# A change to a kernel

A Trainium2 kernel in raw Bass. Each change is traced through the code before it is run; then its result is given, and at the end why.

## The inputs

From the reference program:

~~~python
kernel_name = 'mk_dlrm_tower_d1_rec_r8_8f63c8'
~~~

The reference program's inputs, by name, type and shape:

~~~text
r_dense_features: float32 [2048, 128]
ids: int32 [2048, 26]
tbl_0: float32 [1250, 128]
tbl_1: float32 [1000, 128]
tbl_2: float32 [1250, 128]
tbl_3: float32 [12500, 128]
tbl_4: float32 [1250, 128]
tbl_5: float32 [1000, 128]
tbl_6: float32 [125000, 128]
tbl_7: float32 [1000, 128]
tbl_8: float32 [1250, 128]
tbl_9: float32 [1000, 128]
tbl_10: float32 [12500, 128]
tbl_11: float32 [1250, 128]
tbl_12: float32 [1250, 128]
tbl_13: float32 [1250, 128]
tbl_14: float32 [1250, 128]
tbl_15: float32 [1250, 128]
tbl_16: float32 [1250, 128]
tbl_17: float32 [1000, 128]
tbl_18: float32 [1250, 128]
tbl_19: float32 [1250, 128]
tbl_20: float32 [1000, 128]
tbl_21: float32 [1250, 128]
tbl_22: float32 [1000, 128]
tbl_23: float32 [12500, 128]
tbl_24: float32 [1000, 128]
tbl_25: float32 [1000, 128]
W_top1: float32 [607, 512]
b_top1: float32 [512]
W_top2: float32 [512, 256]
b_top2: float32 [256]
W_top3: float32 [256, 1]
~~~

## The kernel

This version passes the check below.

~~~python
from contextlib import ExitStack
import numpy as np
import concourse.bass as bass
from concourse import mybir
F32, F32R, I32 = mybir.dt.float32, mybir.dt.float32r, mybir.dt.int32
ALU = mybir.AluOpType
RELU, ABS = mybir.ActivationFunctionType.Relu, mybir.ActivationFunctionType.Abs
P = 128
BATCH, D, FEATURES = 2048, 128, 26
TILES = BATCH // P
PER_BLOCK = 4
BLOCKS = TILES // PER_BLOCK
LAST = BLOCKS - 1
COLS = PER_BLOCK * P
PER_HALF = 2
HALF_COLS = PER_HALF * P
VECTORS = FEATURES + 1
REACH = (VECTORS - 1) // 2
PAIRS = VECTORS * REACH
H1, H2 = 512, 256
LAYER1, LAYER2 = H1 // P, H2 // P
TABLE_ROWS = [1250, 1000, 1250, 12500, 1250, 1000, 125000, 1000, 1250, 1000, 12500, 1250, 1250, 1250, 1250, 1250, 1250,
              1000, 1250, 1250, 1000, 1250, 1000, 12500, 1000, 1000]
SLOT_FEATURES = [6, 3, 10, 23, 2, 4, 8, 11, 12, 13, 14, 15, 16, 18, 19, 21, 1, 5, 7, 9, 17, 20, 0, 22, 24, 25]
SLOT_VECTORS = [0] + [f + 1 for f in SLOT_FEATURES]
GATHERED = [18, 14, 16, 16]
MOST_GATHERED = max(GATHERED)
IN_BLOCK = [FEATURES - n for n in GATHERED]
BLOCK_OF = [m for m in range(BLOCKS) for _ in range(IN_BLOCK[m])]
LOOKS = len(BLOCK_OF)
FIRST_LOOK = [sum(IN_BLOCK[:m]) for m in range(BLOCKS + 1)]
SLOT_ORDER = [list(reversed(range(8))), [4, 5, 6, 7, 0, 1, 2, 3, 8, 9, 10, 11], list(reversed(range(10))), list(range(10))]
LOOK_SLOT = [slot for order in SLOT_ORDER for slot in order]
LOOK_FEATURE = [SLOT_FEATURES[GATHERED[m] + LOOK_SLOT[s]] for s, m in enumerate(BLOCK_OF)]
ROWS_K = 125
ROWS_SPRAY = ROWS_K - ROWS_K % 16
CHUNKS = [TABLE_ROWS[f] // ROWS_K for f in LOOK_FEATURE]
TABLE_PLACES = 4
HOT_PLACES = 20
ID_PLACES = 6
LOOK_PLACES = 17
SPLIT_AHEAD = 2
AGAIN = [m > 0 and s - FIRST_LOOK[m] < TABLE_PLACES for s, m in enumerate(BLOCK_OF)]
TABLE_PLACE = []
for s, m in enumerate(BLOCK_OF):
    TABLE_PLACE.append(s if s < TABLE_PLACES else TABLE_PLACE[2 * FIRST_LOOK[m] - 1 - s if AGAIN[s] else s - TABLE_PLACES])
HIGH, LOW = range(2)
GROUPS = [[4, 4, 4, 3, 3], [4, 4, 3, 3], [4, 4, 4, 4], [4, 4, 4, 4]]
IN_QUAD = 4
QUADS = P // IN_QUAD
ROW_TILES = 2
AT_ONCE = 2
SQUARE = AT_ONCE * VECTORS
HALF_P = P // AT_ONCE
SPAN = P // IN_QUAD
LOADED = VECTORS + SPAN
PER_BANK = 8
FILLS = QUADS // PER_BANK
WRAPPED = VECTORS + REACH
F_PER_K = P // REACH
K_PAIRS = F_PER_K * REACH
K_TILES = 1 + PAIRS // K_PAIRS
PAIR_SLICES = K_TILES - 1
STORES = 2 * IN_QUAD
PAIR_LOADS = PAIR_SLICES * IN_QUAD
WEIGHT_LOADS = 7
SHORT_BANKS, LOOK_BANKS, OUT_BANKS = 3, 2, 2
ROW_COLS = {8: 0, 10: 16}
UNITS = [(m, 0, COLS) for m in range(LAST)] + [(LAST, 0, HALF_COLS), (LAST, HALF_COLS, HALF_COLS + P),
                                               (LAST, HALF_COLS + P, COLS)]
STORED = [(t, PER_HALF) for t in range(0, TILES - PER_HALF, PER_HALF)] + [(TILES - 2, 1), (TILES - 1, 1)]
OUTS = LAYER1 + LAYER2 + 1
FIRST, SECOND, THIRD = range(LAYER1), range(LAYER1, LAYER1 + LAYER2), LAYER1 + LAYER2
HALVES_AFTER = [[7, 6, 6, 5], [6, 5, 5, 4], [6, 5, 5, 4]]
OUTS_AFTER = [4, 6, 7, 7]
FIRST_MOVES = [6, 9, 8, 8]
PART_PAIRS = [(HIGH, HIGH), (HIGH, LOW), (LOW, HIGH)]
SPLIT_WEIGHTS = 2
SPLIT_BESIDE = 2
ACT_HOTS = [1, 2, 4, 5, 7]
LOOKS_BEFORE_TURN = 4
START_IDS_AHEAD = 5
DENSE_AFTER = 1
HIGH_BEFORE_TURN = 6
HIGH_PAIR = 6
def high_after(s):
    if s == HIGH_BEFORE_TURN - SPLIT_AHEAD or s == HIGH_PAIR + 1:
        return []
    return [s + SPLIT_AHEAD, s + SPLIT_AHEAD + 1] if s == HIGH_PAIR else [s + SPLIT_AHEAD]
def group_slots(t, g):
    sizes = GROUPS[t // PER_BLOCK]
    first = sum(sizes[:g])
    return range(first, first + sizes[g])
def n_groups(t):
    return len(GROUPS[t // PER_BLOCK])
def groups_by(t):
    return sum(n_groups(i) for i in range(t + 1))
def evens_by(t):
    return sum((n_groups(i) + 1) // 2 for i in range(t + 1))
def odds_by(t):
    return sum(n_groups(i) // 2 for i in range(t + 1))
def turn_use(t, g):
    return groups_by(t - 1) + t * FILLS + g
def fill_use(t, b):
    return groups_by(t) + t * FILLS + b
def gathered_by(t, g):
    return sum(len(group_slots(i, g)) for i in range(t % ROW_TILES, t + 1, ROW_TILES) if g < n_groups(i))
def halves(s):
    c = CHUNKS[s]
    return [range(c // 2), range(c // 2, c)]
def splits_by(s):
    return AGAIN[:s + 1].count(False)
def loads_by(s):
    return sum(TABLE_PLACE[i] == TABLE_PLACE[s] and not AGAIN[i] for i in range(s + 1))
def look_place(s):
    m = BLOCK_OF[s]
    return (LOOK_PLACES - IN_BLOCK[m] if m % 2 == 0 else 0) + LOOK_SLOT[s]
def block_before(s):
    return next((BLOCK_OF[i] for i in reversed(range(FIRST_LOOK[BLOCK_OF[s]])) if look_place(i) == look_place(s)), None)
def chunks_before(s):
    return sum(CHUNKS[:s])
HALF_ENDS = [chunks_before(s) + part[-1] + 1 for s in range(LOOKS) for part in halves(s)]
def runs_of(s, h):
    part = halves(s)[h]
    place, n = (chunks_before(s) + part[0]) % HOT_PLACES, len(part)
    first = min(n, HOT_PLACES - place)
    return [run for run in ((part[0], first, place), (part[0] + first, n - first, 0)) if run[1]]
def by_act(half):
    s, h = divmod(half, 2)
    return h == 1 and s in ACT_HOTS
def hots_by_act(half):
    return sum(by_act(i) for i in range(half + 1))
def hots_by_dve(half):
    return half + 1 - hots_by_act(half)
def halves_beside(t, g):
    before = 2 * IN_BLOCK[0] + sum(HALVES_AFTER[i // PER_BLOCK][i % PER_BLOCK] for i in range(t - 1))
    beside = HALVES_AFTER[(t - 1) // PER_BLOCK][(t - 1) % PER_BLOCK]
    return before + 1 + (g - 1) * beside // (n_groups(t + ROW_TILES) - 2)
def free_places(half):
    if HALF_ENDS[half] <= HOT_PLACES:
        return 0
    last_read = HALF_ENDS[half] - 1 - HOT_PLACES
    return 1 + next(i for i, end in enumerate(HALF_ENDS) if last_read < end)
def look_steps(half):
    s, h = divmod(half, 2)
    part = list(halves(s)[h])
    return [("look", s, part[:2]), ("look", s, part[2:])]
def out_steps(v):
    return ([("product", v, i, k) for i in FIRST for k in range(K_TILES)]
            + [("product", v, i, k) for i in SECOND for k in range(LAYER1)] + [("third", v)])
def matmuls(step):
    return 2 * len(step[2]) if step[0] == "look" else 2
def merge(looks, outs, spread):
    at = [(spread * (i + 0.5) / len(looks), 0, i) for i in range(len(looks))]
    at += [((i + 0.5) / len(outs), 1, i) for i in range(len(outs))]
    return [(looks, outs)[which][i] for _, which, i in sorted(at)]
def work_after(t):
    m, u = divmod(t, PER_BLOCK)
    if m == LAST:
        half, one, two = out_steps(LAST), out_steps(LAST + 1), out_steps(LAST + 2)
        return [out_steps(LAST - 1)[:12], out_steps(LAST - 1)[12:-1], [],
                half[4:-1] + one[:2] + half[-1:] + one[2:-1] + two[:2] + one[-1:] + two[2:]][u]
    first = 2 * FIRST_LOOK[m + 1] + sum(HALVES_AFTER[m][:u])
    looks = [step for half in range(first, first + HALVES_AFTER[m][u]) for step in look_steps(half)]
    outs = out_steps(m - 1)[sum(OUTS_AFTER[:u]):sum(OUTS_AFTER[:u + 1])] if m > 0 else []
    if u == 0:
        return looks[:2 * SPLIT_BESIDE] + merge(looks[2 * SPLIT_BESIDE:], outs, 1.0)
    return merge(looks, outs, 0.8 if u == PER_BLOCK - 1 else 1.0)
def steps_after(t):
    ahead = [("turn", t + 1, g) for g in range(n_groups(t + 1))] if t + 1 < TILES else []
    m, u = divmod(t, PER_BLOCK)
    if m > 1 and u == 0:
        ahead = out_steps(m - 2)[-1:] + ahead
    if t == TILES - 2:
        ahead = ahead[:-1] + out_steps(LAST - 1)[-1:] + out_steps(LAST)[:4] + ahead[-1:]
    return ahead + work_after(t)
STEPS = [steps_after(t) for t in range(TILES)]
START = [step for half in range(2 * IN_BLOCK[0]) for step in look_steps(half)]
START[4 * LOOKS_BEFORE_TURN:4 * LOOKS_BEFORE_TURN] = [("turn", 0, g) for g in range(n_groups(0))]
def done_in(steps):
    ends = []
    for step in steps:
        if step[0] == "turn":
            ends.append(step)
        elif step[0] == "look" and step[2][-1] == CHUNKS[step[1]] - 1:
            ends.append(("look", step[1]))
        elif step[0] == "third":
            ends.append(("out", step[1], THIRD))
        elif step[0] == "product" and step[3] == (K_TILES if step[2] in FIRST else LAYER1) - 1:
            ends.append(("out", step[1], step[2]))
    return ends
ENDS = [done_in(steps) for steps in STEPS]
def looks_in(t):
    return [end[1] for end in ENDS[t] if end[0] == "look"]
def moves_by(t):
    return sum(len(move_parts(tile)) for tile in range(t + 1))
def move_parts(t):
    m, u = divmod(t, PER_BLOCK)
    return [(0, FIRST_MOVES[m]), (FIRST_MOVES[m], IN_BLOCK[m])] if u == 0 else [(0, IN_BLOCK[m])]
def out_number(v, i):
    return v * OUTS + i
def part_of(t):
    h = next(h for h, (first, tiles) in enumerate(STORED) if first <= t < first + tiles)
    return h, t - STORED[h][0]
def unit_parts(v):
    return [h for h, (first, _) in enumerate(STORED) if unit_of(first)[0] == v]
def unit_of(t):
    m, u = divmod(t, PER_BLOCK)
    v = next(v for v, (of, a, b) in enumerate(UNITS) if of == m and a <= u * P < b)
    return v, u - UNITS[v][1] // P
def unit_tiles(v):
    return (UNITS[v][2] - UNITS[v][1]) // P
def pair_rows():
    at = {}
    for a in range(VECTORS):
        for b in range(a + 1, VECTORS):
            at[a, b] = D + len(at)
    rows = []
    for f in range(VECTORS):
        for k in range(1, REACH + 1):
            pair = SLOT_VECTORS[f], SLOT_VECTORS[(f + k) % VECTORS]
            rows.append(at[min(pair), max(pair)])
    return rows
def build(nc, dense, ids, ids_by_feature, tables, W1, b1, W2, b2, W3, y):
    with ExitStack() as ctx:
        def sb(name, shape, dt=F32):
            return ctx.enter_context(nc.sbuf_tensor(name, shape, dt))
        def sem(name):
            return ctx.enter_context(nc.semaphore(name))
        def bank(name):
            return ctx.enter_context(nc.psum_tensor(name, [P, 512], F32))
        all_ids = sb("all_ids", [P, TILES, MOST_GATHERED], I32)
        spread_ids = sb("spread_ids", [P, ID_PLACES, COLS], I32)
        rows = sb("rows", [P, ROW_TILES, MOST_GATHERED, D])
        whole_table, low_table, high_table = [], [], []
        for i in range(TABLE_PLACES):
            shape = [P, max(CHUNKS[s] for s in range(LOOKS) if TABLE_PLACE[s] == i), D]
            with nc.sbuf_tensor(f"whole_table{i}", shape, F32) as whole:
                pass
            whole_table.append(whole)
            low_table.append(sb(f"low_table{i}", shape, F32R))
            high_table.append(sb(f"high_table{i}", shape, F32R))
        table_parts = [high_table, low_table]
        one_hot = sb("one_hot", [P, HOT_PLACES, COLS], F32R)
        chunk_row = {c: sb(f"chunk_row{c}", [P, c]) for c in sorted(set(CHUNKS))}
        identity = sb("identity", [P, P])
        ones = sb("ones", [P, 1])
        first_use = sb("first_use", [P, 1])
        looked_up = sb("looked_up", [P, LOOK_PLACES, COLS])
        all_combined = sb("all_combined", [P, P * VECTORS + LOADED - SQUARE])
        combined = all_combined[:, 0:P * VECTORS].rearrange("d (p v) -> d p v", v=VECTORS)
        all_dots = sb("all_dots", [P, SQUARE * PER_HALF * QUADS])
        with nc.sbuf_tensor("dense_cols", [P, 2, COLS], F32) as dense_cols:
            pass
        low_dense = sb("low_dense", [P, 2, COLS], F32R)
        high_dense = sb("high_dense", [P, COLS], F32R)
        with nc.sbuf_tensor("pairs", [P, PAIR_SLICES, COLS], F32) as pairs:
            pass
        low_pairs = sb("low_pairs", [P, PAIR_SLICES, COLS], F32R)
        high_pairs = sb("high_pairs", [P, PAIR_SLICES, COLS], F32R)
        with nc.sbuf_tensor("w1_again", [P, H1], F32) as w1_again:
            pass
        hidden1 = sb("hidden1", [P, LAYER1, COLS])
        hidden2 = sb("hidden2", [P, LAYER2, PER_BLOCK, P])
        with nc.sbuf_tensor("w1", [P, K_TILES, H1], F32) as w1:
            pass
        low_w1 = sb("low_w1", [P, K_TILES, H1], F32R)
        high_w1 = sb("high_w1", [P, K_TILES, H1], F32R)
        w1_parts = [high_w1, low_w1]
        pairs_parts = [high_pairs, low_pairs]
        w2 = sb("w2", [P, LAYER1, H2])
        w3 = sb("w3", [P, LAYER2])
        bias1 = sb("bias1", [P, LAYER1])
        bias2 = sb("bias2", [P, LAYER2])
        y_sb = sb("y_sb", [P, TILES])
        block_scratch = [nc.dram_tensor(f"block_scratch{i}", (P, WRAPPED, PER_HALF * QUADS), F32).ap() for i in range(2)]
        last_scratch = [nc.dram_tensor(f"last_scratch{i}", (P, WRAPPED, STORED[2 * LAST + i][1] * QUADS), F32).ap()
                        for i in range(len(STORED) - 2 * LAST)]
        short_bank = [bank(f"short_bank{i}") for i in range(SHORT_BANKS)]
        row_bank = bank("row_bank")
        look_bank = [bank(f"look_bank{i}") for i in range(LOOK_BANKS)]
        out_bank = [bank(f"out_bank{i}") for i in range(OUT_BANKS)]
        ids_loaded = sem("ids_loaded")
        spread_loaded = [sem(f"spread_loaded{i}") for i in range(ID_PLACES)]
        table_loaded = [sem(f"table_loaded{i}") for i in range(TABLE_PLACES)]
        table_high = sem("table_high")
        table_split = sem("table_split")
        weights_loaded = sem("weights_loaded")
        weights_folded = sem("weights_folded")
        weights_high = sem("weights_high")
        weights_split = sem("weights_split")
        weights_whole = sem("weights_whole")
        inputs_high = sem("inputs_high")
        inputs_split = sem("inputs_split")
        identity_cleared = sem("identity_cleared")
        constants_ready = sem("constants_ready")
        row_bank_ready = sem("row_bank_ready")
        gathered = [[sem(f"gathered{i}_{g}") for g in range(max(len(of) for of in GROUPS))] for i in range(ROW_TILES)]
        dense_loaded = [sem(f"dense_loaded{i}") for i in range(2)]
        one_hot_ready = sem("one_hot_ready")
        act_distances = sem("act_distances")
        act_hot_ready = sem("act_hot_ready")
        ones_ready = sem("ones_ready")
        half_done = sem("half_done")
        look_copied = sem("look_copied")
        look_moved = sem("look_moved")
        turned_done = sem("turned_done")
        even_copied = sem("even_copied")
        odd_copied = sem("odd_copied")
        dense_copied = sem("dense_copied")
        dots_done = sem("dots_done")
        dots_copied = sem("dots_copied")
        out_done = sem("out_done")
        out_copied = sem("out_copied")
        late_copied = sem("late_copied")
        scratch_stored = [sem(f"scratch_stored{i}") for i in range(5)]
        pairs_loaded = [sem(f"pairs_loaded{i}") for i in range(4)]
        y_stored = sem("y_stored")
        block = ctx.enter_context(nc.Block())
        ids_by_tile = ids.rearrange("(p t) f -> p t f", t=TILES)
        def fill_bank(t, b):
            return short_bank[fill_use(t, b) % SHORT_BANKS]
        def turn_bank(t, g):
            return short_bank[turn_use(t, g) % SHORT_BANKS]
        def bank_row(c):
            return row_bank[:, ROW_COLS[c]:ROW_COLS[c] + c]
        def group_views(t, g):
            slots = group_slots(t, g)
            return (combined[:, :, 1 + slots[0]:2 + slots[-1]],
                    turn_bank(t, g)[:, 0:len(slots) * P].rearrange("d (s p) -> d p s", s=len(slots)))
        def landed(t, g):
            return gathered[t % ROW_TILES][g], 16 * gathered_by(t, g)
        def part_stored(h):
            if h < 2 * LAST:
                return scratch_stored[h % 2], STORES * 16 * (h // 2 + 1)
            return scratch_stored[2 + h - 2 * LAST], STORES * 16
        def loaded(v):
            return pairs_loaded[max(0, v - LAST + 1)], PAIR_LOADS * len(unit_parts(v)) * 16 * (v + 1 if v < LAST else 1)
        def copied(n):
            return (out_copied, n + 1) if n < LAST * OUTS else (late_copied, n + 1 - LAST * OUTS)
        def dots_of(h):
            first, tiles = STORED[h]
            at = first % PER_HALF * SQUARE * QUADS
            return all_dots[:, at:at + SQUARE * tiles * QUADS].rearrange("p (c q) -> p c q", c=SQUARE)
        def weight_parts(w):
            return w[:, 0, :], w[0:K_PAIRS, 1:K_TILES, :]
        def input_views(m):
            return [(dense_cols[:, m % 2, :], high_dense[:], low_dense[:, m % 2, :]),
                    (pairs[0:K_PAIRS], high_pairs[0:K_PAIRS], low_pairs[0:K_PAIRS])]
        def scratch_of(h):
            return block_scratch[h % 2] if h < 2 * LAST else last_scratch[h - 2 * LAST]
        def store_dots(h, j):
            to, of = scratch_of(h)[j * SPAN:(j + 1) * SPAN], dots_of(h)
            row, c = j // AT_ONCE * HALF_P + j % AT_ONCE * VECTORS, j % AT_ONCE * VECTORS
            return [(to[:, 1:VECTORS, :], of[row:row + SPAN, c + 1:c + VECTORS, :]),
                    (to[:, VECTORS:WRAPPED, :], of[row:row + SPAN, c:c + REACH, :])]
        def load_pairs(v, h, k, j):
            first, tiles = STORED[h]
            u = first - UNITS[v][0] * PER_BLOCK - UNITS[v][1] // P
            to = pairs[0:K_PAIRS, k, UNITS[v][1]:UNITS[v][2]].rearrange("p (j q) -> p j q", j=IN_QUAD)
            step = WRAPPED + 1
            at = step * F_PER_K * k + 1
            of = scratch_of(h)[j * SPAN:(j + 1) * SPAN].rearrange("f g q -> (f g) q")[at:at + step * F_PER_K]
            of = of.rearrange("(f k) q -> f k q", k=step)[:, 0:REACH]
            return to[:, j, u * QUADS:(u + tiles) * QUADS], of
        def bias_and_place(v, i):
            m, a, b = UNITS[v]
            of = out_bank[out_number(v, i) % OUT_BANKS]
            if i in FIRST:
                return bias1[:, i:i + 1], hidden1[:, i, a:b], of[:, 0:b - a]
            o = i - LAYER1
            return (bias2[:, o:o + 1],
                    hidden2[:, o, a // P:b // P, :].rearrange("h u (i j) -> h j u i", j=IN_QUAD),
                    of[:, 0:b - a].rearrange("h (j u i) -> h j u i", j=IN_QUAD, u=unit_tiles(v)))
        def result_and_place(v):
            m, a, b = UNITS[v]
            return (y_sb[:, m * PER_BLOCK + a // P:m * PER_BLOCK + b // P],
                    out_bank[out_number(v, THIRD) % OUT_BANKS][:, a // P:b // P])
        @block.sync
        def _(sp):
            def load_dense(m):
                if m > 1:
                    sp.wait_ge(out_done, out_number(m - 2, LAYER1))
                    sp.wait_ge(dense_copied, (m - 1) * PER_BLOCK)
                sp.dma_start(dense_cols[:, m % 2, :], dense[:, m * COLS:(m + 1) * COLS]).then_inc(dense_loaded[m % 2], 16)
            def load_ids(s):
                i = s % ID_PLACES
                sp.dma_start(spread_ids[:, i, :], ids_by_feature[s:s + 1, :].to_broadcast([P, COLS])).then_inc(
                    spread_loaded[i], 16)
            def load_table(s):
                i = TABLE_PLACE[s]
                t = tables[LOOK_FEATURE[s]].rearrange("(p c) d -> p c d", c=CHUNKS[s])
                for a, b in ((0, ROWS_SPRAY), (ROWS_SPRAY, ROWS_K)):
                    sp.dma_start(whole_table[i][a:b, 0:CHUNKS[s], :], t[a:b]).then_inc(table_loaded[i], 16)
            def load_ids_in_place_of(s):
                sp.wait_ge(one_hot_ready, hots_by_dve(2 * s + 1))
                if by_act(2 * s + 1):
                    sp.wait_ge(act_hot_ready, hots_by_act(2 * s + 1))
                load_ids(s + ID_PLACES)
            def load_next_table(s):
                if s + TABLE_PLACES < LOOKS and not AGAIN[s + TABLE_PLACES]:
                    sp.wait_ge(half_done, 2 * (s + 1))
                    load_table(s + TABLE_PLACES)
            def load_ahead(s):
                if s + ID_PLACES < LOOKS:
                    load_ids_in_place_of(s)
                load_next_table(s)
            def load_weights():
                sp.dma_start(w1[:, 0, :], W1[0:D, :]).then_inc(weights_loaded, 16)
                sp.dma_start(w1_again[:], W1[D + PAIRS:D + PAIRS + D, :]).then_inc(weights_loaded, 16)
                sp.dma_start(w1[0:K_PAIRS, 1:K_TILES, :],
                             W1[D:D + PAIRS, :].rearrange("(k p) n -> p k n", p=K_PAIRS)).then_inc(weights_loaded, 16)
                sp.dma_start(w2[:], W2.rearrange("(k p) n -> p k n", p=P)).then_inc(weights_loaded, 16)
                with nc.allow_non_contiguous_dma(reason="a few hundred words of biases, once"):
                    sp.dma_start(w3[:], W3.rearrange("(k p) o -> p (k o)", p=P)).then_inc(weights_loaded, 16)
                    sp.dma_start(bias1[:], b1.rearrange("(k p) -> p k", p=P)).then_inc(weights_loaded, 16)
                    sp.dma_start(bias2[:], b2.rearrange("(k p) -> p k", p=P)).then_inc(weights_loaded, 16)
            def store_part(h, samples):
                sp.wait_ge(dots_copied, sum(STORED[h]) * FILLS)
                if h > 1 and h % 2 == 0 and h < 2 * LAST:
                    sp.wait_ge(*loaded(h // 2 - 1))
                for j in samples:
                    for to, of in store_dots(h, j):
                        sp.dma_start(to, of).then_inc(part_stored(h)[0], 16)
            def load_part(h, samples):
                v = unit_of(STORED[h][0])[0]
                sp.wait_ge(*part_stored(h))
                if v > 0:
                    sp.wait_ge(out_done, out_number(UNITS[v][0] - 1, LAYER1))
                for j in samples:
                    for k in range(PAIR_SLICES):
                        to, of = load_pairs(v, h, k, j)
                        sp.dma_start(to, of).then_inc(loaded(v)[0], 16)
            sp.dma_start(all_ids[:], ids_by_tile).then_inc(ids_loaded, 16)
            for s in range(TABLE_PLACES):
                load_ids(s)
                load_table(s)
            for s in range(TABLE_PLACES, START_IDS_AHEAD):
                load_ids(s)
            for s in range(IN_BLOCK[0]):
                load_next_table(s)
                if s + START_IDS_AHEAD < ID_PLACES:
                    load_ids(s + START_IDS_AHEAD)
                else:
                    load_ids_in_place_of(s + START_IDS_AHEAD - ID_PLACES)
                if s == DENSE_AFTER:
                    load_dense(0)
            for s in range(IN_BLOCK[0] + START_IDS_AHEAD - ID_PLACES, IN_BLOCK[0]):
                load_ids_in_place_of(s)
            load_dense(1)
            for t in range(TILES):
                m, u = divmod(t, PER_BLOCK)
                looks = looks_in(t)
                last = t == TILES - 1
                ends = [h for h, part in enumerate(STORED) if t + 1 == sum(part)]
                for h in ends:
                    store_part(h, range(IN_QUAD // 2) if last else range(IN_QUAD))
                for h in ends:
                    if h % 2 == 1 or h >= 2 * LAST:
                        load_part(h, range(IN_QUAD // 2) if last else range(IN_QUAD))
                for s in looks:
                    load_ahead(s)
                if u == PER_BLOCK - 2 and m < LAST:
                    load_part(2 * m, range(IN_QUAD))
                if t == 0:
                    load_weights()
                if u == PER_BLOCK - 2 and m > 0 and m + 1 < BLOCKS:
                    load_dense(m + 1)
            sp.wait_ge(*copied(LAST * OUTS - 1))
            sp.wait_ge(*copied(len(UNITS) * OUTS - 1))
            sp.dma_start(y.rearrange("(p t) o -> p (t o)", t=TILES), y_sb[:]).then_inc(y_stored, 16)
            sp.wait_ge(y_stored, 16)
        @block.gpsimd
        def _(pool):
            def gather(t, groups):
                for g in groups:
                    for slot in group_slots(t, g):
                        nc.gpsimd.indirect_dma_start(
                            rows[:, t % ROW_TILES, slot, :], None, tables[SLOT_FEATURES[slot]][:, :],
                            bass.IndirectOffsetOnAxis(ap=all_ids[:, t, slot:slot + 1], axis=0)).then_inc(gathered[t % ROW_TILES][g], 16)
            nc.gpsimd.memset(ones[:], 1.0).then_inc(ones_ready, 1)
            nc.gpsimd.memset(identity[:], 0.0).then_inc(identity_cleared, 1)
            nc.gpsimd.memset(all_combined[:, P * VECTORS:], 0.0).then_inc(constants_ready, 1)
            for c in chunk_row:
                nc.gpsimd.iota(chunk_row[c][:], pattern=[[1, c]], base=0, channel_multiplier=c,
                               allow_small_or_imprecise_dtypes=True).then_inc(constants_ready, 1)
            pool.wait_ge(identity_cleared, 1)
            nc.gpsimd.affine_select(out=identity[:], in_=identity[:], compare_op=ALU.not_equal, fill=1.0, base=0,
                                    pattern=[[-1, P]], channel_multiplier=1).then_inc(constants_ready, 1)
            pool.wait_ge(ids_loaded, 16)
            for t in range(ROW_TILES):
                gather(t, range(n_groups(t)))
            for t in range(TILES - ROW_TILES):
                pool.wait_ge(turned_done, groups_by(t))
                gather(t + ROW_TILES, range(1))
                for g in range(1, n_groups(t + ROW_TILES) - 1):
                    if 0 < t <= LAST * PER_BLOCK:
                        pool.wait_ge(half_done, halves_beside(t, g))
                    gather(t + ROW_TILES, range(g, g + 1))
                pool.wait_ge(dots_done, (t + 1) * FILLS - 1)
                gather(t + ROW_TILES, range(n_groups(t + ROW_TILES) - 1, n_groups(t + ROW_TILES)))
        @block.tensor
        def _(pe):
            def look_up(s, chunks):
                c_all = CHUNKS[s]
                if chunks[0] == 0:
                    if s >= LOOK_BANKS:
                        pe.wait_ge(look_copied, s - LOOK_BANKS + 1)
                    pe.wait_ge(table_split, splits_by(s))
                h = int(chunks[0] >= c_all // 2)
                if by_act(2 * s + h):
                    pe.wait_ge(act_hot_ready, hots_by_act(2 * s + h))
                else:
                    pe.wait_ge(one_hot_ready, hots_by_dve(2 * s + h))
                for c in chunks:
                    for part in (HIGH, LOW):
                        last = nc.tensor.matmul(look_bank[s % LOOK_BANKS][:], table_parts[part][TABLE_PLACE[s]][0:ROWS_K, c, :],
                                                one_hot[0:ROWS_K, (chunks_before(s) + c) % HOT_PLACES, :],
                                                start=(c == 0 and part == HIGH), stop=(c == c_all - 1 and part == LOW))
                if chunks[-1] in (c_all // 2 - 1, c_all - 1):
                    last.then_inc(half_done, 1)
            def out_use(v, i):
                return out_bank[out_number(v, i) % OUT_BANKS]
            def wait_for_bank(v, i):
                if out_number(v, i) >= OUT_BANKS:
                    pe.wait_ge(*copied(out_number(v, i) - OUT_BANKS))
            def product(v, i, k):
                m, a, b = UNITS[v]
                if k == 0:
                    wait_for_bank(v, i)
                out = out_use(v, i)[:, 0:b - a]
                if i in FIRST:
                    rows_k, last_k = (P if k == 0 else K_PAIRS), K_TILES - 1
                    if m < LAST:
                        if i == 0 and k == 0:
                            pe.wait_ge(weights_split, 1)
                            pe.wait_ge(inputs_split, m + 1)
                        of_parts = ([high_dense[:], low_dense[:, m % 2, :]] if k == 0 else
                                    [of[0:K_PAIRS, k - 1, :] for of in pairs_parts])
                        for weight, of in PART_PAIRS:
                            last = nc.tensor.matmul(out, w1_parts[weight][0:rows_k, k, i * P:(i + 1) * P], of_parts[of],
                                                    start=(k == 0 and weight == of), stop=(k == last_k and weight == LOW))
                    else:
                        if i == 0 and k == 0:
                            pe.wait_ge(weights_whole, 1)
                            pe.wait_ge(dense_loaded[m % 2], (m // 2 + 1) * 16)
                        if i == 0 and k == 1:
                            pe.wait_ge(*loaded(v))
                        of = dense_cols[:, m % 2, a:b] if k == 0 else pairs[0:K_PAIRS, k - 1, a:b]
                        last = nc.tensor.matmul(out, w1[0:rows_k, k, i * P:(i + 1) * P], of, start=(k == 0), stop=(k == last_k))
                else:
                    o, last_k = i - LAYER1, LAYER1 - 1
                    pe.wait_ge(*copied(out_number(v, k)))
                    last = nc.tensor.matmul(out, w2[:, k, o * P:(o + 1) * P], hidden1[:, k, a:b], start=(k == 0),
                                            stop=(k == last_k))
                if k == last_k:
                    last.then_inc(out_done, 1)
            def third(v):
                m, a, b = UNITS[v]
                wait_for_bank(v, THIRD)
                pe.wait_ge(*copied(out_number(v, THIRD) - 1))
                for u in range(a // P, b // P):
                    for k in range(LAYER2):
                        last = nc.tensor.matmul(out_use(v, THIRD)[:, u:u + 1], hidden2[:, k, u, :], w3[:, k:k + 1],
                                                start=(k == 0), stop=(k == LAYER2 - 1))
                last.then_inc(out_done, 1)
            def wait_for_use(n):
                before = n - SHORT_BANKS
                if before < 0:
                    return
                t = next(t for t in range(TILES) if before < fill_use(t, FILLS))
                if before >= fill_use(t, 0):
                    pe.wait_ge(dots_copied, t * FILLS + before - fill_use(t, 0) + 1)
                elif (before - turn_use(t, 0)) % 2 == 0:
                    pe.wait_ge(even_copied, evens_by(t - 1) + (before - turn_use(t, 0)) // 2 + 1)
                else:
                    pe.wait_ge(odd_copied, odds_by(t - 1) + (before - turn_use(t, 0)) // 2 + 1)
            def turn_group(t, g):
                wait_for_use(turn_use(t, g))
                if t == 0 and g == 0:
                    pe.wait_ge(constants_ready, 2 + len(chunk_row))
                pe.wait_ge(*landed(t, g))
                for q, slot in enumerate(group_slots(t, g)):
                    last = nc.tensor.transpose(turn_bank(t, g)[:, q * P:(q + 1) * P], rows[:, t % ROW_TILES, slot, :], identity[:])
                last.then_inc(turned_done, 1)
            def dot_tile(t):
                pe.wait_ge(even_copied, evens_by(t))
                pe.wait_ge(odd_copied, odds_by(t))
                pe.wait_ge(dense_copied, t + 1)
                pe.wait_ge(look_moved, moves_by(t))
                for b in range(FILLS):
                    wait_for_use(fill_use(t, b))
                    for q in range(PER_BANK):
                        for j in range(0, IN_QUAD, AT_ONCE):
                            at = ((b * PER_BANK + q) * IN_QUAD + j) * VECTORS
                            row = j // AT_ONCE * HALF_P
                            last = nc.tensor.matmul(fill_bank(t, b)[row:row + LOADED, q * SQUARE:(q + 1) * SQUARE],
                                                    all_combined[:, at:at + LOADED], all_combined[:, at:at + SQUARE],
                                                    start=True, stop=True)
                    last.then_inc(dots_done, 1)
            def work(steps):
                for kind, *of in steps:
                    if kind == "look":
                        look_up(*of)
                    elif kind == "product":
                        product(*of)
                    elif kind == "third":
                        third(*of)
                    else:
                        turn_group(*of)
            work(START)
            for t in range(TILES):
                dot_tile(t)
                work(STEPS[t])
        @block.scalar
        def _(act):
            def high_part(s):
                if s >= LOOKS or AGAIN[s]:
                    return
                i, c = TABLE_PLACE[s], CHUNKS[s]
                if s >= TABLE_PLACES:
                    act.wait_ge(half_done, 2 * (s - TABLE_PLACES + 1))
                act.wait_ge(table_loaded[i], loads_by(s) * 32)
                nc.scalar.copy(high_table[i][0:ROWS_K, 0:c, :], whole_table[i][0:ROWS_K, 0:c, :]).then_inc(table_high, 1)
            def make_half(half):
                s, h = divmod(half, 2)
                act.wait_ge(spread_loaded[s % ID_PLACES], (s // ID_PLACES + 1) * 16)
                if free_places(half):
                    act.wait_ge(half_done, free_places(half))
                for c in halves(s)[h]:
                    row = chunk_row[CHUNKS[s]][:, c:c + 1]
                    last = nc.scalar.activation(one_hot[:, (chunks_before(s) + c) % HOT_PLACES, :],
                                                spread_ids[:, s % ID_PLACES, :], ABS, bias=row, scale=-1.0)
                last.then_inc(act_distances, 1)
                act.wait_ge(act_distances, hots_by_act(half))
                for c, n, place in runs_of(s, h):
                    hots = one_hot[:, place:place + n, :]
                    last = nc.scalar.activation(hots, hots, RELU, bias=ones[:, 0:1], scale=-1.0)
                last.then_inc(act_hot_ready, 1)
            def copy_look(s):
                if block_before(s) is not None:
                    act.wait_ge(look_moved, moves_by(block_before(s) * PER_BLOCK + PER_BLOCK - 1))
                act.wait_ge(half_done, 2 * (s + 1))
                nc.scalar.copy(looked_up[:, look_place(s), :], look_bank[s % LOOK_BANKS][:]).then_inc(look_copied, 1)
            def wait_for_tile(t):
                if t > 0:
                    act.wait_ge(dots_done, t * FILLS)
            def move_looks(t, first, last):
                m, u = divmod(t, PER_BLOCK)
                for a, b in move_parts(t):
                    if u == 0 and not first <= a < last:
                        continue
                    s = min(range(FIRST_LOOK[m] + a, FIRST_LOOK[m] + b), key=look_place)
                    slot, place = LOOK_SLOT[s], look_place(s)
                    act.wait_ge(look_copied, FIRST_LOOK[m] + b)
                    wait_for_tile(t)
                    nc.scalar.copy(combined[:, :, 1 + GATHERED[m] + slot:1 + GATHERED[m] + slot + b - a],
                                   looked_up[:, place:place + b - a, u * P:(u + 1) * P].rearrange("d n p -> d p n")).then_inc(
                                       look_moved, 1)
            def copy_dense(t):
                m, u = divmod(t, PER_BLOCK)
                v, place = unit_of(t)
                _, a, b = UNITS[v]
                act.wait_ge(dense_loaded[m % 2], (m // 2 + 1) * 16)
                wait_for_tile(t)
                nc.scalar.copy(
                    combined[:, :, 0].rearrange("d (i j) -> d j i", j=IN_QUAD),
                    dense_cols[:, m % 2, a:b].rearrange("d (j u i) -> d u j i", j=IN_QUAD, u=unit_tiles(v))[:, place]).then_inc(
                        dense_copied, 1)
            def copy_group(t, g):
                act.wait_ge(turned_done, groups_by(t - 1) + g + 1)
                wait_for_tile(t)
                to, of = group_views(t, g)
                nc.scalar.copy(to, of).then_inc(odd_copied, 1)
            def copy_dots(t, b):
                h, place = part_of(t)
                if h > 0 and place == 0 and b == 0:
                    act.wait_ge(*part_stored(min(h - 1, 2 * LAST)))
                act.wait_ge(dots_done, t * FILLS + b + 1)
                at = place * QUADS + b * PER_BANK
                nc.scalar.copy(dots_of(h)[:, :, at:at + PER_BANK],
                               fill_bank(t, b)[:, 0:PER_BANK * SQUARE].rearrange("p (q c) -> p c q", q=PER_BANK)).then_inc(
                                   dots_copied, 1)
            def copy_out(v, i):
                if (v, i) == (0, 0):
                    act.wait_ge(weights_loaded, WEIGHT_LOADS * 16)
                act.wait_ge(out_done, out_number(v, i) + 1)
                if i == THIRD:
                    to, of = result_and_place(v)
                    nc.scalar.copy(to, of).then_inc(out_copied, 1)
                else:
                    bias, to, of = bias_and_place(v, i)
                    nc.scalar.activation(to, of, RELU, bias=bias).then_inc(out_copied, 1)
            def high_weights():
                act.wait_ge(weights_folded, 1)
                for to, of in zip(weight_parts(high_w1), weight_parts(w1)):
                    last = nc.scalar.copy(to, of)
                last.then_inc(weights_high, 1)
            def high_inputs(m):
                act.wait_ge(*loaded(m))
                for whole, high, _ in input_views(m):
                    last = nc.scalar.copy(high, whole)
                last.then_inc(inputs_high, 1)
            def copy_ends(ends):
                for kind, *of in ends:
                    if kind == "turn":
                        t, g = of
                        if g == 0 and t > PER_BLOCK and t % PER_BLOCK == 1:
                            high_inputs(t // PER_BLOCK - 1)
                        if g == 0 and t > 0:
                            move_looks(t, 0, FIRST_MOVES[t // PER_BLOCK])
                        if g % 2 == 1:
                            copy_group(t, g)
                    elif kind == "look":
                        s, = of
                        copy_look(s)
                        m = BLOCK_OF[s]
                        for ahead in high_after(s):
                            high_part(ahead)
                        if s == FIRST_MOVES[0] - 1:
                            move_looks(0, 0, FIRST_MOVES[0])
                        if s == FIRST_LOOK[m + 1] - 1:
                            move_looks(m * PER_BLOCK, FIRST_MOVES[m], IN_BLOCK[m])
                        if s + SPLIT_AHEAD in ACT_HOTS[1:]:
                            make_half(2 * (s + SPLIT_AHEAD) + 1)
                    elif of[0] < LAST:
                        copy_out(*of)
            act.wait_ge(ones_ready, 1)
            nc.scalar.activation(first_use[:], ones[:], ABS)
            high_part(0)
            act.wait_ge(constants_ready, 2 + len(chunk_row))
            high_part(1)
            make_half(2 * ACT_HOTS[0] + 1)
            start = done_in(START)
            copy_ends(start[:LOOKS_BEFORE_TURN])
            high_part(HIGH_BEFORE_TURN)
            copy_dense(0)
            copy_ends(start[LOOKS_BEFORE_TURN:])
            for t in range(TILES):
                for b in range(FILLS):
                    copy_dots(t, b)
                if t + 1 < TILES:
                    copy_dense(t + 1)
                    copy_ends(ENDS[t])
                if t == SPLIT_WEIGHTS:
                    high_weights()
            v, h = len(UNITS) - 1, len(STORED) - 1
            act.wait_ge(dots_copied, TILES * FILLS)
            for j in range(IN_QUAD // 2, IN_QUAD):
                for to, of in store_dots(h, j):
                    nc.scalar.dma_start(to, of).then_inc(part_stored(h)[0], 16)
            act.wait_ge(*part_stored(h))
            act.wait_ge(out_done, out_number(LAST - 1, LAYER1))
            for j in range(IN_QUAD // 2, IN_QUAD):
                for k in range(PAIR_SLICES):
                    to, of = load_pairs(v, h, k, j)
                    nc.scalar.dma_start(to, of).then_inc(loaded(v)[0], 16)
        @block.vector
        def _(dve):
            def split_table(s):
                i, c = TABLE_PLACE[s], CHUNKS[s]
                dve.wait_ge(table_high, splits_by(s))
                nc.vector.tensor_tensor(low_table[i][0:ROWS_K, 0:c, :], whole_table[i][0:ROWS_K, 0:c, :],
                                        high_table[i][0:ROWS_K, 0:c, :], ALU.subtract).then_inc(table_split, 1)
            def make_half(half):
                s, h = divmod(half, 2)
                if h == 0:
                    dve.wait_ge(spread_loaded[s % ID_PLACES], (s // ID_PLACES + 1) * 16)
                if free_places(half):
                    dve.wait_ge(half_done, free_places(half))
                for c, n, place in runs_of(s, h):
                    last = nc.vector.tensor_tensor(
                        one_hot[:, place:place + n, :], spread_ids[:, s % ID_PLACES:s % ID_PLACES + 1, :].to_broadcast([P, n, COLS]),
                        bank_row(CHUNKS[s])[:, c:c + n].unsqueeze(2).to_broadcast([P, n, COLS]), ALU.is_equal)
                last.then_inc(one_hot_ready, 1)
                if not AGAIN[s] and (h == 0 if s < FIRST_LOOK[1] else h == 1 or by_act(half + 1)):
                    split_table(s)
            def copy_group(t, g):
                dve.wait_ge(turned_done, groups_by(t - 1) + g + 1)
                if t > 0:
                    dve.wait_ge(dots_done, t * FILLS)
                to, of = group_views(t, g)
                nc.vector.tensor_copy(to, of).then_inc(even_copied, 1)
            def copy_out(v, i):
                dve.wait_ge(out_done, out_number(v, i) + 1)
                if i == THIRD:
                    to, of = result_and_place(v)
                    nc.vector.tensor_copy(to, of).then_inc(late_copied, 1)
                else:
                    bias, to, of = bias_and_place(v, i)
                    nc.vector.tensor_scalar(to, of, bias, 0.0, ALU.add, ALU.max).then_inc(late_copied, 1)
            def fold_weights():
                dve.wait_ge(weights_loaded, WEIGHT_LOADS * 16)
                nc.vector.tensor_tensor(w1[:, 0, :], w1[:, 0, :], w1_again[:], ALU.add).then_inc(weights_folded, 1)
            def low_weights():
                dve.wait_ge(weights_high, 1)
                for to, of, high in zip(weight_parts(low_w1), weight_parts(w1), weight_parts(high_w1)):
                    last = nc.vector.tensor_tensor(to, of, high, ALU.subtract)
                last.then_inc(weights_split, 1)
            def whole_weights():
                dve.wait_ge(out_done, out_number(LAST - 1, LAYER1))
                for to, low, high in zip(weight_parts(w1), weight_parts(low_w1), weight_parts(high_w1)):
                    last = nc.vector.tensor_tensor(to, high, low, ALU.add)
                last.then_inc(weights_whole, 1)
            def low_inputs(m):
                dve.wait_ge(inputs_high, m + 1)
                for whole, high, low in input_views(m):
                    last = nc.vector.tensor_tensor(low, whole, high, ALU.subtract)
                last.then_inc(inputs_split, 1)
            def make(made, count):
                for half in range(made, min(made + count, 2 * LOOKS)):
                    if not by_act(half):
                        make_half(half)
                return min(made + count, 2 * LOOKS)
            dve.wait_ge(constants_ready, 2 + len(chunk_row))
            for c, row in chunk_row.items():
                nc.vector.tensor_copy(bank_row(c), row[:]).then_inc(row_bank_ready, 1)
            dve.wait_ge(row_bank_ready, len(chunk_row))
            made = make(0, 2 * LOOKS_BEFORE_TURN + 2)
            for g in range(0, n_groups(0), 2):
                copy_group(0, g)
            made = make(made, 2 * IN_BLOCK[0] - made + 4)
            for t in range(LAST * PER_BLOCK):
                for g in range(0, n_groups(t + 1), 2):
                    copy_group(t + 1, g)
                if t > 0 and t % PER_BLOCK == 0:
                    low_inputs(t // PER_BLOCK - 1)
                made = make(made, HALVES_AFTER[t // PER_BLOCK][t % PER_BLOCK])
                if t == SPLIT_WEIGHTS - 1:
                    fold_weights()
                if t == SPLIT_WEIGHTS:
                    low_weights()
            for t in range(LAST * PER_BLOCK, TILES):
                if t + 1 < TILES:
                    for g in range(0, n_groups(t + 1), 2):
                        copy_group(t + 1, g)
                if t == LAST * PER_BLOCK:
                    low_inputs(LAST - 1)
                if t == TILES - 3:
                    whole_weights()
                for kind, *of in ENDS[t]:
                    if kind == "out" and of[0] >= LAST:
                        copy_out(*of)
_INS = (['r_dense_features', 'ids'] + [f'tbl_{i}' for i in range(FEATURES)]
        + ['W_top1', 'b_top1', 'W_top2', 'b_top2', 'W_top3'])
def kernel(**inputs):
    import concourse.bacc as bacc
    from concourse.bass_utils import run_bass_kernel_spmd as run
    nc = bacc.Bacc("TRN2", target_bir_lowering=False, num_devices=1, dynamic_dma_scratch_size=4096)
    order = list(range(D)) + pair_rows() + list(range(D + PAIRS, D + PAIRS + D))
    arrays, args = {}, {}
    for name in _INS:
        a = np.asarray(inputs[name])
        if name == 'W_top1':
            a = a[np.array(order)]
        if name == 'ids':
            a = a[:, SLOT_FEATURES[:MOST_GATHERED]]
        if name == 'r_dense_features':
            a = a.reshape(QUADS, IN_QUAD, TILES, D)
            columns = []
            for m, first, last in UNITS:
                t = a[:, :, m * PER_BLOCK + first // P:m * PER_BLOCK + last // P, :]
                columns.append(t.transpose(3, 1, 2, 0).reshape(D, last - first))
            a = np.concatenate(columns, axis=1)
        a = np.ascontiguousarray(a)
        arrays["in_" + name] = a
        args[name] = nc.dram_tensor("in_" + name, a.shape, mybir.dt.from_np(a.dtype), kind="ExternalInput").ap()
    a = np.asarray(inputs['ids']).reshape(P, BLOCKS, PER_BLOCK, FEATURES).transpose(1, 3, 2, 0)
    a = np.ascontiguousarray(a[BLOCK_OF, LOOK_FEATURE].reshape(LOOKS, COLS))
    arrays["in_ids_by_feature"] = a
    by_feature = nc.dram_tensor("in_ids_by_feature", a.shape, mybir.dt.from_np(a.dtype), kind="ExternalInput").ap()
    y = nc.dram_tensor("out_y", (BATCH, 1), F32, kind="ExternalOutput").ap()
    build(nc, args['r_dense_features'], args['ids'], by_feature, [args[f'tbl_{i}'] for i in range(FEATURES)],
          args['W_top1'], args['b_top1'], args['W_top2'], args['b_top2'], args['W_top3'], y)
    return run(nc, [arrays], core_ids=[0]).results[0]["out_y"]
~~~

## The check

Each version is built for the chip and then run in the instruction-level simulator with its race detector on. The run must end, and the outputs must be finite and agree with the reference within bounds. A version can fail by a data race, a semaphore race, a deadlock, NaN or inf, wrong values, a read of memory that it has not written, or a refusal by the build. The simulator fills memory that was never written with NaN and refuses most reads of bytes that still belong to an earlier tile.

## Change 1, to the kernel above

~~~diff
--- before.py
+++ after.py
@@ -78,13 +78,12 @@
 SPLIT_WEIGHTS = 2
 SPLIT_BESIDE = 2
 ACT_HOTS = [1, 2, 4, 5, 7]
-LOOKS_BEFORE_TURN = 4
+LOOKS_BEFORE_TURN = 7
 START_IDS_AHEAD = 5
 DENSE_AFTER = 1
-HIGH_BEFORE_TURN = 6
 HIGH_PAIR = 6
 def high_after(s):
-    if s == HIGH_BEFORE_TURN - SPLIT_AHEAD or s == HIGH_PAIR + 1:
+    if s == HIGH_PAIR + 1:
         return []
     return [s + SPLIT_AHEAD, s + SPLIT_AHEAD + 1] if s == HIGH_PAIR else [s + SPLIT_AHEAD]
 def group_slots(t, g):
@@ -733,7 +732,6 @@
             make_half(2 * ACT_HOTS[0] + 1)
             start = done_in(START)
             copy_ends(start[:LOOKS_BEFORE_TURN])
-            high_part(HIGH_BEFORE_TURN)
             copy_dense(0)
             copy_ends(start[LOOKS_BEFORE_TURN:])
             for t in range(TILES):
~~~

### Trace

1. The diff, in order.
- `LOOKS_BEFORE_TURN` goes from 4 to 7. It sets where tile 0's turn steps enter `START` (PE), the ACT slice `start[:LOOKS_BEFORE_TURN]`, and the DVE count `2 * LOOKS_BEFORE_TURN + 2`.
- `HIGH_BEFORE_TURN` is removed, and `high_after(4)` becomes `[6]` instead of `[]`.
- `high_part(HIGH_BEFORE_TURN)` before `copy_dense(0)` is removed. Affected: `high_table`, `table_high`.

2. Is every high part still made once and in order? `high_part(0)` and `(1)` are explicit. Then looks 0 to 5 give 2, 3, 4, 5, 6, 7; look 6 gives 8 and 9; look 7 gives none; look 8 gives 10. `AGAIN` holds for s = 8..11, so those return. No other use of the removed name is left. `table_high` counts tables 0..7 in order.

3. `START` has 8 looks of 4 steps, 32 in all. The turns enter at 28: PE runs looks 0..6 (halves 0..13), turns g = 0..4, then look 7. `done_in` gives looks 0..6 as its first seven ends, matching the ACT slice.

4. DVE now runs `make(0, 16)`, then `copy_group(0, 0/2/4)`, then `make(16, 16 - 16 + 4)`, ending at 20. The old counts were 10 and then 10, also ending at 20, so later tiles are unshifted.

5. Can DVE need a half that PE makes only after the turns? Chunks for features 25, 24, 22, 0, 20, 17, 9, 7 are 8, 8, 8, 10, 8, 8, 8, 8. `HALF_ENDS` runs 4, 8, 12, 16, 20, 24, 29, 34, 38, 42, 46, 50, 54, 58, 62, 66. `free_places(12)`: last_read 33, wait 8. Half 13: 37, wait 9. Half 14: 41, wait 10. Half 15 (ACT): 45, wait 11. PE delivers 14 before the turns, so none needs look 7.

6. Does `split_table(7)`, now ahead of `copy_group(0, 0)`, close a cycle? It waits `table_high` 8, from `high_part(7)` after `copy_look(5)`, which needs `half_done` 12. `high_part(7)` itself needs `half_done` 8 and `table_loaded[3]` 64; SP issues that load at s = 3 after `half_done` 8. PE look 5 needs `table_split` 6 (half 10, `table_high` 6, `high_part(5)` after look 3) and ACT half 11, made after look 3 with `free_places` 8. All lie before the turns.

7. Look 6 on PE needs `table_split` 7. DVE's split 6 follows half 12 and needs `high_part(6)`, now after `copy_look(4)`: `half_done` 10, plus its own 6. Look 4 needs split 4 and ACT half 9, made after look 2. Look 6 also needs `look_copied` 5, which comes from look 4's copy. No turn enters this chain.

8. ACT after look 5: `move_looks(0, 0, 6)` waits `look_copied` 6. The six looks have slots 7..2, so the minimum is s = 5 and the vectors written are 21..26, all copied. It now precedes `copy_dense(0)`, which writes vector 0; the turn copies write 1..18. These are disjoint. `dot_tile(0)` still waits `even_copied`, `odd_copied`, `dense_copied` and `look_moved` 2.

9. ACT `make_half(15)` after look 5 needs ids 7, second load of place 1. SP loads it at s = 2, after DVE half 2 and ACT half 3. Its write over earlier places waits `half_done` 11, a PE completion count. The order 3, 5, 9, 11, 15 is kept, with `act_distances` 5 between its two passes.

10. Turns: uses 0..4 over three short banks. Group 3 waits `even_copied` 1 and group 4 `odd_copied` 1. DVE reaches `copy_group(0, 0)` after half 14. ACT reaches group 1 after `copy_look(6)` (`half_done` 14) and `copy_dense(0)`, whose load SP issues at s = 1. Pool gathers tiles 0 and 1 with no wait on looks. Both banks are freed.

11. Look 7 then needs `table_split` 8, `look_copied` 6, DVE half 14 and `act_hot_ready` 5, all made already. DVE half 19 (last_read 61) waits 15, supplied by look 7's first half. SP's last start wait is for halves 14 and 15, also supplied. Tile 0's remaining move (6, 8) follows `copy_look(7)`.

12. Are the reused one-hot places ordered across engines? Half 14 holds chunks 58..61, places 18, 19, 0, 1, last written by ACT half 9 and read by PE. `half_done` 10 orders both. The Trainium skill says matmuls complete in program order and engine-attached increments fire on completion, so this count stands for finished reads.

13. No shape, address or operand changes. The riskiest new placement is `split_table(7)` ahead of the first DVE turn copy; it closes on `high_after(5) = [7]` running in the ACT slice before any turn. The forecast is a clean finish with the same arithmetic.

Verdict before the run: it passes the check (chance of passing: 95 in 100).

### Result

The version passed the check. It also gave the right result on a Trainium2 chip.

## Why change 1 passed

A near version deadlocked:

~~~text
DeadlockException: Deadlock detected!
simulate(): machine quiescent with 8 timeline(s) still parked — deadlock:
  Core 0: DVE waits for ACT, ACT waits for PE, PE waits for DVE.
  Core 0: DVE is stuck at I-4767 (TensorTensor, kernel.py:763): table_high (Sem111) is 7 and must be >= 8. ACT I-4172 (TensorCopy, kernel.py:624) would add 1, but comes 3 instructions after I-4167, where ACT is stuck; 20 more instructions would add to it.
  Core 0: ACT is stuck at I-4167 (TensorCopy, kernel.py:644): half_done (Sem139) is 14 and must be >= 16. PE I-1430 (Matmult, kernel.py:517) would add 1, but comes 8 instructions after I-1421, where PE is stuck; 65 more instructions would add to it.
[cut]
~~~

From that version to this one:

~~~diff
--- before.py
+++ after.py
@@ -79,11 +79,10 @@
 SPLIT_BESIDE = 2
 ACT_HOTS = [1, 2, 4, 5, 7]
-LOOKS_BEFORE_TURN = 8
+LOOKS_BEFORE_TURN = 7
 START_IDS_AHEAD = 5
 DENSE_AFTER = 1
-HIGH_BEFORE_TURN = 6
 HIGH_PAIR = 6
 def high_after(s):
-    if s == HIGH_BEFORE_TURN - SPLIT_AHEAD or s == HIGH_PAIR + 1:
+    if s == HIGH_PAIR + 1:
         return []
     return [s + SPLIT_AHEAD, s + SPLIT_AHEAD + 1] if s == HIGH_PAIR else [s + SPLIT_AHEAD]
@@ -734,5 +733,4 @@
             start = done_in(START)
             copy_ends(start[:LOOKS_BEFORE_TURN])
-            high_part(HIGH_BEFORE_TURN)
             copy_dense(0)
             copy_ends(start[LOOKS_BEFORE_TURN:])
~~~

The delicate place is the count `table_high`. It names no table: `split_table(s)` only waits `splits_by(s)`, so `high_part` calls must run in table order and ahead of the looks that need them. `high_after(4)` now gives `[6]`, so parts 0 and 1 run before the ACT slice and parts 2 to 7 run in order inside it. Part 6 needs `half_done` 6 and part 7 needs 8, both met by earlier looks. DVE can therefore make splits 6 and 7 before looks 6 and 7.

The near version kept `HIGH_BEFORE_TURN = 6`, so `high_after(4)` was empty, but with 8 the slice held all eight looks and `high_part(HIGH_BEFORE_TURN)` followed them. Parts 0 to 5 and 7 gave 7, as the message reads. Split 7 needed 8. ACT stood at `copy_look(7)`, needing `half_done` 16 at 14, ahead of part 6. PE likely stood at look 7's `table_split` wait for 8.

By the code, split 6's wait for 7 was met there by part 7, not by part 6; the message does not report this. The original kernel was protected because its slice ended after look 3, putting part 6 before part 7. The deciding rule comes from the code and the message: a count must be supplied without passing through its own waiter.

The trace in hindsight. The forecast was right. Steps 2, 6 and 7 decided it: parts in order, `high_part(7)` after `copy_look(5)`, `high_part(6)` after `copy_look(4)`. Recounting gives the same half ends 4 to 66, `free_places` 8, 9, 10 and 11 for halves 12 to 15, 15 for half 19, DVE total 20, and one-hot places 18, 19, 0, 1. No step rested on left-out lines. The simulator run settles that the start does not deadlock there; the separate chip result was right as well. Step 13 named `split_table(7)` before the first turn copy as riskiest, which is the split where DVE stuck in the near version.

To carry over. When a change moves the point where one engine's work list is cut, check each producer call placed after the cut: it must still precede every look that needs it, and calls feeding one shared count must keep the order its waiters assume.
